# A change to a kernel

A Trainium2 kernel in Tile. Each change is traced through the code before it is run; then its result is given, and at the end why.

## The inputs

From the reference program:

~~~python
kernel_name = 'mk_gnn_preln_d1_gnn_r8_954763'
_drawn_inputs = setup_inputs
def setup_inputs(seed: int=0):
    np.random.seed(seed)
    _w = jnp.asarray
    def _rec_inputs():
        import jax
        import jax.numpy as jnp
        _gk = jax.random.key(seed)
        x = -0.000202 + 1 * jax.random.normal(jax.random.fold_in(_gk, 1), (12500, 128), jnp.float32)
        src = jax.random.randint(jax.random.fold_in(_gk, 2), (400000,), 0, 12500, jnp.int32)
        dst = jax.random.randint(jax.random.fold_in(_gk, 3), (400000,), 0, 12500, jnp.int32)
        _o = jnp.argsort(dst, stable=True)
        src = src[_o]
        dst = dst[_o]
        return (x, src, dst)
    x, src, dst = _rec_inputs()
    def _L0_gnn_setup():
        import jax, jax.numpy as jnp
        import numpy as np
        N_NODES = 6250
        N_EDGES = 100000
        DIM = 128
        BN_EPS = 1e-05
        key = jax.random.key(seed)
        ks = jax.random.split(key, 12)
        d = DIM
        s = 1.0 / np.sqrt(d)
        x = jax.random.normal(ks[0], (N_NODES, d), dtype=jnp.float32)
        edge_index = jax.random.randint(ks[1], (2, N_EDGES), 0, N_NODES, dtype=jnp.int64)
        W_msg = jax.random.uniform(ks[2], (d, d), jnp.float32, -s, s)
        b_msg = jax.random.uniform(ks[3], (d,), jnp.float32, -s, s)
        sa = 1.0 / np.sqrt(2 * d)
        W_att = jax.random.uniform(ks[4], (2 * d, 1), jnp.float32, -sa, sa)
        b_att = jax.random.uniform(ks[5], (1,), jnp.float32, -sa, sa)
        W_ih = jax.random.uniform(ks[6], (3 * d, d), jnp.float32, -s, s)
        b_ih = jax.random.uniform(ks[7], (3 * d,), jnp.float32, -s, s)
        W_hh = jax.random.uniform(ks[8], (3 * d, d), jnp.float32, -s, s)
        b_hh = jax.random.uniform(ks[9], (3 * d,), jnp.float32, -s, s)
        gamma = jnp.ones((d,), jnp.float32)
        beta = jnp.zeros((d,), jnp.float32)
        return {'x': x, 'edge_index': edge_index, 'W_msg': W_msg, 'b_msg': b_msg, 'W_att': W_att, 'b_att': b_att, 'W_ih': W_ih, 'b_ih': b_ih, 'W_hh': W_hh, 'b_hh': b_hh, 'gamma': gamma, 'beta': beta}
    _L0_gnn_all = _L0_gnn_setup()
    _L0_gnn_in = {k: v for k, v in _L0_gnn_all.items() if k in ('W_msg', 'b_msg', 'W_att', 'b_att', 'W_ih', 'b_ih', 'W_hh', 'b_hh', 'gamma', 'beta')}
    del _L0_gnn_all
    return {'x': x, 'src': src, 'dst': dst, 'L0_gnn_W_msg': _L0_gnn_in['W_msg'], 'L0_gnn_b_msg': _L0_gnn_in['b_msg'], 'L0_gnn_W_att': _L0_gnn_in['W_att'], 'L0_gnn_b_att': _L0_gnn_in['b_att'], 'L0_gnn_W_ih': _L0_gnn_in['W_ih'], 'L0_gnn_b_ih': _L0_gnn_in['b_ih'], 'L0_gnn_W_hh': _L0_gnn_in['W_hh'], 'L0_gnn_b_hh': _L0_gnn_in['b_hh'], 'L0_gnn_gamma': _L0_gnn_in['gamma'], 'L0_gnn_beta': _L0_gnn_in['beta']}
def setup_inputs(seed=0):
    import zlib
    import numpy as np
    out = dict(_drawn_inputs(seed))
    spreads = {'L0_gnn_gamma': (1.0, 0.2), 'L0_gnn_beta': (0.0, 0.1)}
    factors = {'L0_gnn_b_ih': 4.688, 'L0_gnn_b_hh': 4.889}
    for name, (base, spread) in spreads.items():
        noise = np.random.default_rng([zlib.crc32(name.encode()), seed]).standard_normal(out[name].shape)
        drawn = base * np.exp(spread * noise) if base else spread * noise
        out[name] = jnp.asarray(drawn.astype(out[name].dtype))
    for name, factor in factors.items():
        out[name] = (out[name] * factor).astype(out[name].dtype)
    return out
~~~

## The kernel

This version passes the check below. Lines that stand in the diff are not repeated here, as marked.

~~~python
from contextlib import ExitStack
import concourse.bass as bass
import concourse.tile as tile
# ... lines 4 to 9 stand in the diff
PSUM = bass.MemoryType.PSUM
DRAM = bass.MemoryType.DRAM
N = 12500
# ... lines 13 to 38 stand in the diff
    ident = const.tile([P, P], F32, name="ident")
    nc.vector.tensor_scalar(ident, jp, 0.0, None, op0=OP.is_equal)
# ... lines 41 to 125 stand in the diff
            nb = len(bl)
            xt = lp.tile([P, 4, D], F32, name="xt")
            full = n // P
            nc.sync.dma_start(xt[:, 0:full, :],
                              x[n0:n0 + full * P, :].rearrange("(t p) d -> p t d", p=P))
            if n % P:
                nc.sync.dma_start(xt[:n % P, full, :], x[n0 + full * P:n0 + n, :])
            mv = lp.tile([P, 4, 2], F32, name="mv")
            for j, k in bl:
                st = lp.tile([P, 6], F32, name="st")
                nc.vector.bn_stats(st[:k], xt[:k, j, :])
                nc.vector.bn_aggr(mv[:k, j, :], st[:k])
            rstd = lp.tile([P, 4, 1], F32, name="rstd")
            nmr = lp.tile([P, 4, 1], F32, name="nmr")
            for j0, j1, k in ((0, full, P), (full, nb, n % P)):
                if j0 == j1:
                    continue
                r = rstd[:k, j0:j1, :]
                nc.vector.tensor_scalar(r, mv[:k, j0:j1, 1:2], LN_EPS, None, op0=OP.add)
                nc.scalar.activation(r, r, AF.Sqrt)
                nc.vector.reciprocal(r, r)
                nc.vector.scalar_tensor_tensor(nmr[:k, j0:j1, :], mv[:k, j0:j1, 0:1], -1.0, r,
                                               op0=OP.mult, op1=OP.mult)
            ht = lp.tile([P, 4, D], F32, name="ht")
            pt = lps.tile([P, G], F32, name="pt")
            for j, k in bl:
# ... lines 152 to 200 stand in the diff
        nc.vector.tensor_mul(a[:, 0:1], a[:, 0:1], gb[:, 0:1])
        nc.vector.tensor_mul(a[:, 1:2], mv[:, 0:1], a[:, 0:1])
        nc.vector.tensor_sub(a[:, 1:2], gb[:, 1:2], a[:, 1:2])
        for g in range(NG):
            n0, n = group(g)
            full = n // P
            xr = pool.tile([P, 4, D], F32, name="xr")
            nc.sync.dma_start(xr[:, 0:full, :],
                              x[n0:n0 + full * P, :].rearrange("(t p) d -> p t d", p=P))
# ... lines 210 to 221 stand in the diff
            nc.vector.tensor_add(xr[:, 0:full, :], pt[:, 0:full, :], xr[:, 0:full, :])
            nc.scalar.dma_start(out[n0:n0 + full * P, :].rearrange("(t p) d -> p t d", p=P),
                                xr[:, 0:full, :])
            if n % P:
# ... lines 226 to 277 stand in the diff
    with tc.If(rv < E):
        with tc.tile_pool(name="sl", bufs=2) as sp, \
                tc.tile_pool(name="slp", bufs=1, space=PSUM) as sps:
            zero = sp.tile([P, D], F32, name="zero", bufs=1)
            nc.vector.memset(zero, 0.0)
            for r0 in range(0, N + P, P):
                k = min(P, N + P - r0)
                nc.sync.dma_start(aggd[r0:r0 + k, :], zero[:k])
            before = sp.tile([P, P], F32, name="before", bufs=1)
            nc.vector.tensor_scalar(before, jp, 0.0, None, op0=OP.is_lt)
            dump = sp.tile([P, 1], F32, name="dump", bufs=1)
            nc.gpsimd.iota(dump, pattern=[[0, 1]], base=N, channel_multiplier=1,
                           allow_small_or_imprecise_dtypes=True)
            with tc.For_i(0, E, P) as e0:
                si = sp.tile([P, 1], I32, name="si")
                di = sp.tile([P, 1], I32, name="di")
                with nc.allow_non_contiguous_dma(reason="one index per partition"):
                    nc.sync.dma_start(si, src[bass.ds(e0, P)].rearrange("(p o) -> p o", o=1))
                    nc.sync.dma_start(di, dst[bass.ds(e0, P)].rearrange("(p o) -> p o", o=1))
                gs = sp.tile([P, TW], F32, name="gs")
                gd = sp.tile([P, TW], F32, name="gd")
                ga = sp.tile([P, D], F32, name="ga")
                for t, tab, i in ((gs, table, si), (gd, table, di), (ga, aggd, di)):
                    nc.gpsimd.indirect_dma_start(
                        out=t, out_offset=None, in_=tab,
                        in_offset=bass.IndirectOffsetOnAxis(ap=i[:, 0:1], axis=0))
                att = sp.tile([P, 1], F32, name="att")
                nc.scalar.activation(att, gs[:, D:D + 1], AF.Sigmoid, bias=gd[:, D + 1:D + 2])
                nc.vector.tensor_scalar(gs[:, 0:D], gs[:, 0:D], att, None, op0=OP.mult)
                df = sp.tile([P, 1], F32, name="df")
                nc.vector.tensor_copy(df, di)
                db = sp.tile([P, P], F32, name="db")
                nc.vector.tensor_copy(db, df.to_broadcast([P, P]))
                pd = sps.tile([P, P], F32, name="pd")
                nc.tensor.transpose(pd, db, ident)
                eq = sp.tile([P, P], F32, name="eq")
                nc.vector.tensor_scalar(eq, pd, df, None, op0=OP.is_equal)
                pm = sps.tile([P, D], F32, name="pms")
                nc.tensor.matmul(pm, eq, gs[:, 0:D], start=True, stop=True)
                nc.vector.tensor_add(ga, pm, ga)
                nf = sp.tile([P, 1], F32, name="nf")
                nc.vector.scalar_tensor_tensor(db, eq, 1.0, before, op0=OP.mult, op1=OP.mult,
                                               accum_out=nf)
                dd = sp.tile([P, 1], F32, name="ddi")
                nc.vector.tensor_scalar(nf, nf, 1.0, None, op0=OP.min)
                nc.vector.tensor_sub(dd, dump, df)
                nc.vector.tensor_mul(dd, dd, nf)
                wi = sp.tile([P, 1], I32, name="wi")
                nc.vector.tensor_add(wi, dd, df)
                nc.gpsimd.indirect_dma_start(
                    out=aggd, out_offset=bass.IndirectOffsetOnAxis(ap=wi[:, 0:1], axis=0),
                    in_=ga, in_offset=None)
        with tc.tile_pool(name="sg", bufs=2) as sp, \
                tc.tile_pool(name="sgp", bufs=1, space=PSUM) as sps:
            for g in range(NG):
                n0, n = group(g)
                at = sp.tile([P, 4, D], F32, name="at")
                pt = sps.tile([P, G], F32, name="ptr")
                for j, k in blocks(n):
                    nc.sync.dma_start(at[:k, j, :], aggd[n0 + j * P:n0 + j * P + k, :])
                    nc.tensor.transpose(pt[:, j * P:j * P + k], at[:k, j, :], ident[:k, :k])
                agg = sp.tile([P, G], F32, name="agg2")
                nc.vector.tensor_copy(agg[:, :n], pt[:, :n])
                gru(sp, sps, g, agg[:, :n])
            finish(sp, sps)
_INS = ["x", "src", "dst", "L0_gnn_W_msg", "L0_gnn_b_msg", "L0_gnn_W_att", "L0_gnn_b_att", "L0_gnn_W_ih",
        "L0_gnn_b_ih", "L0_gnn_W_hh", "L0_gnn_b_hh", "L0_gnn_gamma", "L0_gnn_beta"]
def kernel(**inputs):
    import numpy as _np
    import concourse.bacc as _bacc
    import concourse.tile as _tile
    from concourse.bass_utils import run_bass_kernel_spmd as _run
    nc = _bacc.Bacc("TRN2", target_bir_lowering=False, num_devices=1)
    arrays, args = {}, []
    for name in _INS:
# ... lines 353 to 358 stand in the diff
    r = _run(nc, [arrays], core_ids=[0])
    return r.results[0]["out_0"]
~~~

## The check

Each version is built for the chip and then run in the instruction-level simulator with its race detector on. The run must end, and the outputs must be finite and agree with the reference within bounds. A version can fail by a data race, a semaphore race, a deadlock, NaN or inf, wrong values, a read of memory that it has not written, or a refusal by the build. The simulator fills memory that was never written with NaN and refuses most reads of bytes that still belong to an earlier tile. Tile gives a tile its slot at its first write; tiles of one tag take their slots in the order in which the code first writes them, while other ready work may be reordered; a deadlock over slots is found when the kernel is built. The race detector takes semaphore waits and drains, with what follows from them, as order. Queue order serves between TensorE's matmuls and transposes, except in the row-tile case below; on another engine it does not order a compute instruction's write after an earlier compute instruction's read, whatever the distance. It also counts as data races, when nothing orders them, two engines on one PSUM bank and 32-partition quadrant, reads included; two matmuls from different row tiles of one tiling mode into one bank and quadrant; and two Pool instructions in which different Q7 cores both read or both write the same 16 partitions, the cores being counted from each operand's start partition. A wait on an engine's compute instruction covers its earlier compute instructions. Most reads of SBUF or PSUM bytes last written under another tensor's name are refused, padding included.

## Change 1, to the kernel above

~~~diff
--- before.py
+++ after.py
@@ -4,6 +4,7 @@
 from concourse import mybir
 from concourse._compat import with_exitstack
 F32 = mybir.dt.float32
+BF16 = mybir.dt.bfloat16
 I32 = mybir.dt.int32
 AF = mybir.ActivationFunctionType
 OP = mybir.AluOpType
@@ -13,26 +14,40 @@
 D = 128
 E = 400000
 P = 128
+NB = -(-N // P)
+NBF = N // P
+REM = N - NBF * P
 NCH = E // P
 G = 512
 NG = -(-N // G)
-W = 128
-TW = 132
+TW = 130
 LN_EPS = 1e-5
 BN_EPS = 1e-5
-PER = N / NCH
+PER = N // NCH
+XB = 44
+D0 = XB * P
+SL = 64
+NT0 = -(-(P // PER * XB + 47) // P)
+W = 96
+C0 = (D0 - W // 2) // PER
+T0 = C0 // P
+NT = NCH // P
+RT = NCH - NT * P
+HH = NB // 2
+NSTEP = 16
 def win0(c):
-    return min(max(int(PER) * c + 2 - W // 2, 0), N - W)
+    return min(max(PER * c + 2 - W // 2, D0), N - W)
 def rows(ap, offset, dims):
     return bass.AP(tensor=ap.tensor, offset=ap.offset + offset, ap=dims)
 @with_exitstack
 def gnn_kernel(ctx: ExitStack, tc: tile.TileContext, x, src, dst, w_msg, b_msg, w_att, b_att,
-               w_ih, b_ih, w_hh, b_hh, gamma, beta, out):
+               w_ih, b_ih, w_hh, b_hh, gamma, beta, pairs, out):
     nc = tc.nc
     const = ctx.enter_context(tc.tile_pool(name="const", bufs=1))
-    keep = ctx.enter_context(tc.tile_pool(name="keep", bufs=1))
     dram = ctx.enter_context(tc.tile_pool(name="dram", bufs=1, space=DRAM))
     table = dram.tile([N, TW], F32, name="table")
+    hTd = dram.tile([P, N], F32, name="hTd")
+    hnd = dram.tile([P, N], F32, name="hnd")
     aggd = dram.tile([N + P, D], F32, name="aggd")
     jp = const.tile([P, P], I32, name="jp")
     nc.gpsimd.iota(jp, pattern=[[1, P]], base=0, channel_multiplier=-1)
@@ -41,85 +56,127 @@
     iota_w = const.tile([P, W], F32, name="iota_w")
     nc.gpsimd.iota(iota_w, pattern=[[1, W]], base=0, channel_multiplier=0,
                    allow_small_or_imprecise_dtypes=True)
-    ones = const.tile([P, P], F32, name="ones")
-    nc.vector.memset(ones, 1.0)
+    ilo = const.tile([P, P, 2], BF16, name="ilo")
+    nc.gpsimd.iota(ilo, pattern=[[1, P], [0, 2]], base=1, channel_multiplier=0,
+                   allow_small_or_imprecise_dtypes=True)
+    ihi = const.tile([P, NB, 2], BF16, name="ihi")
+    nc.gpsimd.iota(ihi, pattern=[[P, NB], [0, 2]], base=0, channel_multiplier=0,
+                   allow_small_or_imprecise_dtypes=True)
+    onec = const.tile([P, 1], F32, name="onec")
+    nc.vector.memset(onec, 1.0)
     wcat = const.tile([P, TW], F32, name="wcat")
     bcat = const.tile([P, TW], F32, name="bcat")
-    nc.vector.memset(wcat, 0.0)
     nc.vector.memset(bcat, 0.0)
-    nc.sync.dma_start(wcat[:, 0:D], w_msg)
-    nc.sync.dma_start(wcat[:, D:D + 1], w_att[0:D, :])
-    nc.sync.dma_start(wcat[:, D + 1:D + 2], w_att[D:2 * D, :])
-    nc.sync.dma_start(bcat[:, 0:D], rows(b_msg, 0, [[0, P], [1, D]]))
-    nc.sync.dma_start(bcat[:, D + 1:D + 2], rows(b_att, 0, [[0, P], [1, 1]]))
-    batt = bcat[:, D + 1:D + 2]
+    nc.scalar.dma_start(wcat[:, 0:D], w_msg)
+    nc.scalar.dma_start(wcat[:, D:D + 1], w_att[0:D, :])
+    nc.scalar.dma_start(wcat[:, D + 1:D + 2], w_att[D:2 * D, :])
+    nc.scalar.dma_start(bcat[:, 0:D], rows(b_msg, 0, [[0, P], [1, D]]))
+    nc.scalar.dma_start(bcat[:, D:D + 1], rows(b_att, 0, [[0, P], [1, 1]]))
     wa2 = const.tile([P, P], F32, name="wa2")
     nc.vector.tensor_copy(wa2, wcat[:, D + 1:D + 2].to_broadcast([P, P]))
-    wraw = const.tile([P, 6, D], F32, name="wraw")
-    nc.scalar.dma_start(wraw[:, 0:3, :], w_ih.rearrange("(g p) d -> p g d", p=P))
-    nc.scalar.dma_start(wraw[:, 3:6, :], w_hh.rearrange("(g p) d -> p g d", p=P))
     braw = const.tile([P, 6], F32, name="braw")
     gb = const.tile([P, 2], F32, name="gb")
-    with nc.allow_non_contiguous_dma(reason="a few vectors"):
-        nc.scalar.dma_start(braw[:, 0:3], b_ih.rearrange("(g p) -> p g", p=P))
-        nc.scalar.dma_start(braw[:, 3:6], b_hh.rearrange("(g p) -> p g", p=P))
-        nc.scalar.dma_start(gb[:, 0:1], rows(gamma, 0, [[1, P], [1, 1]]))
-        nc.scalar.dma_start(gb[:, 1:2], rows(beta, 0, [[1, P], [1, 1]]))
     brz = const.tile([P, 2], F32, name="brz")
-    nc.vector.tensor_add(brz, braw[:, 0:2], braw[:, 3:5])
     wT = const.tile([P, 6, P], F32, name="wT")
-    hT = keep.tile([P, N], F32, name="hT")
-    hn = keep.tile([P, N], F32, name="hn")
-    dloc = keep.tile([P, NCH], F32, name="dloc")
-    sidx = keep.tile([P, NCH], I32, name="sidx")
-    stats = keep.tile([P, NG, 6], F32, name="stats")
-    cnt = keep.tile([P, 2], F32, name="cnt")
-    okay = keep.tile([1, 1], I32, name="okay")
+    stats = const.tile([P, NG, 6], F32, name="stats")
+    NCNT = XB // 4 + 1
+    cnt = const.tile([P, NCNT], F32, name="cnt")
+    okay = const.tile([1, 1], I32, name="okay")
+    tab = const.tile([P, NB, TW], F32, name="tab")
+    lh = const.tile([P, XB, 2, SL], BF16, name="lh")
+    dloc = const.tile([P, NCH - C0], F32, name="dloc")
+    sidx = const.tile([P, NCH - C0], I32, name="sidx")
     def group(g):
         return g * G, min(G, N - g * G)
     def blocks(n):
         return [(j, min(P, n - j * P)) for j in range(-(-n // P))]
-    with tc.tile_pool(name="edges", bufs=1) as ep, \
-            tc.tile_pool(name="eps", bufs=3, space=PSUM) as eps:
-        NT = NCH // P
-        RT = NCH - NT * P
-        with tc.tile_pool(name="wps", bufs=2, space=PSUM) as wps:
-            for i in range(6):
-                t = wps.tile([P, P], F32, name="t")
-                nc.tensor.transpose(t, wraw[:, i, :], ident)
-                nc.vector.tensor_copy(wT[:, i, :], t)
-        w0 = ep.tile([P, NCH], F32, name="w0")
-        nc.gpsimd.iota(w0, pattern=[[int(PER), NCH]], base=2 - W // 2, channel_multiplier=0,
+    with tc.tile_pool(name="edges", bufs=1) as ep, tc.tile_pool(name="ell", bufs=4) as lp4, \
+            tc.tile_pool(name="eps", bufs=2, space=PSUM) as eps, \
+            tc.tile_pool(name="ln", bufs=3) as lp, \
+            tc.tile_pool(name="lps", bufs=2, space=PSUM) as lps:
+        smp = ep.tile([P, NT0], I32, name="smp")
+        with nc.allow_non_contiguous_dma(reason="one in 128"):
+            nc.sync.dma_start(smp, rows(dst, 0, [[P, P], [P * P, NT0]]))
+        smf = ep.tile([P, NT0], F32, name="smf")
+        nc.vector.tensor_copy(smf, smp)
+        sbc = ep.tile([P, NT0 * P], F32, name="sbc")
+        for t0 in range(0, NT0, 4):
+            ps = eps.tile([P, 4 * P], F32, name="ps")
+            n = min(4, NT0 - t0)
+            for t in range(n):
+                nc.tensor.matmul(ps[:, t * P:(t + 1) * P],
+                                 smf[:, t0 + t:t0 + t + 1].to_broadcast([P, P]), ident,
+                                 start=True, stop=True)
+            nc.scalar.copy(sbc[:, t0 * P:(t0 + n) * P], ps[:, :n * P])
+        pcol = ep.tile([P, XB], F32, name="pcol")
+        nc.gpsimd.iota(pcol, pattern=[[P, XB]], base=0, channel_multiplier=1,
                        allow_small_or_imprecise_dtypes=True)
-        nc.vector.tensor_scalar(w0, w0, 0.0, float(N - W), op0=OP.max, op1=OP.min)
-        for name, e, eng in (("s", src, nc.sync), ("d", dst, nc.scalar)):
-            raw = ep.tile([P, NT + 1, P], I32, name=f"raw_{name}")
-            eng.dma_start(raw[:, 0:NT, :], rows(e, 0, [[P, P], [P * P, NT], [1, P]]))
-            eng.dma_start(raw[:RT, NT, :], rows(e, NT * P * P, [[P, RT], [1, P]]))
-            f = ep.tile([P, NT + 1, P], F32, name=f"f_{name}")
-            nc.vector.tensor_copy(f[:, 0:NT, :], raw[:, 0:NT, :])
-            nc.vector.tensor_copy(f[:RT, NT, :], raw[:RT, NT, :])
-            for t0 in range(0, NT + 1, 4):
-                ps = eps.tile([P, 4 * P], F32, name="ps")
-                n = 0
-                for t in range(t0, min(t0 + 4, NT + 1)):
-                    k = P if t < NT else RT
-                    nc.tensor.transpose(ps[:, n:n + k], f[:k, t, :], ident[:k, :k])
-                    n += k
-                c = slice(t0 * P, t0 * P + n)
-                if name == "s":
-                    nc.vector.tensor_copy(sidx[:, c], ps[:, :n])
-                else:
-                    nc.vector.tensor_sub(dloc[:, c], ps[:, :n], w0[:, c])
-        ge = ep.tile([P, NCH], F32, name="ge")
-        nc.vector.tensor_scalar(ge, dloc, 0.0, None, op0=OP.is_ge)
-        nc.vector.scalar_tensor_tensor(w0, dloc, float(W), ge, op0=OP.is_lt, op1=OP.mult,
-                                       accum_out=cnt[:, 0:1])
-        pc = eps.tile([P, 4 * P], F32, name="ps")
-        nc.tensor.matmul(pc[0:1, 0:1], cnt[:, 0:1], ones[:, 0:1], start=True, stop=True)
-        nc.vector.tensor_copy(okay, pc[0:1, 0:1])
-    with tc.tile_pool(name="ln", bufs=3) as lp, \
-            tc.tile_pool(name="lps", bufs=2, space=PSUM) as lps:
+        ones = ep.tile([P, P], F32, name="ones")
+        nc.vector.memset(ones, 1.0)
+        rowf = ep.tile([P, XB], F32, name="rowf")
+        rowi = ep.tile([P, XB], I32, name="rowi")
+        offf = ep.tile([P, XB], F32, name="offf")
+        offi = ep.tile([P, XB], I32, name="offi")
+        base = ep.tile([P, XB], F32, name="base")
+        nc.gpsimd.iota(base, pattern=[[P // PER, XB]], base=-16, channel_multiplier=0,
+                       allow_small_or_imprecise_dtypes=True)
+        nc.vector.tensor_scalar(base, base, -1.0, None, op0=OP.max)
+        for q0 in range(0, XB, 11):
+            q = slice(q0, min(q0 + 11, XB))
+            for b in range(q.start, q.stop):
+                k0, k1 = max(32 * b - 15, 0), 32 * b + 47
+                junk = lp4.tile([P, P], F32, name="junk")
+                nc.vector.scalar_tensor_tensor(junk[:, :k1 - k0], sbc[:, k0:k1], pcol[:, b:b + 1],
+                                               ones[:, :k1 - k0], op0=OP.is_lt, op1=OP.mult,
+                                               accum_out=rowf[:, b:b + 1])
+            nc.vector.tensor_add(rowf[:, q], rowf[:, q], base[:, q])
+            nc.vector.tensor_scalar(rowf[:, q], rowf[:, q], 0.0, None, op0=OP.max)
+            nc.vector.tensor_copy(rowi[:, q], rowf[:, q])
+            for b in range(q.start, q.stop):
+                rt = lp4.tile([P, P], I32, name="rt", bufs=12)
+                nc.gpsimd.indirect_dma_start(
+                    out=rt, out_offset=None, in_=dst.rearrange("(r c) -> r c", c=P),
+                    in_offset=bass.IndirectOffsetOnAxis(ap=rowi[:, b:b + 1], axis=0))
+                junk = lp4.tile([P, P], F32, name="junk")
+                nc.vector.scalar_tensor_tensor(junk, rt, pcol[:, b:b + 1], ones,
+                                               op0=OP.is_lt, op1=OP.mult,
+                                               accum_out=offf[:, b:b + 1])
+            nc.vector.scalar_tensor_tensor(offf[:, q], rowf[:, q], float(P), offf[:, q],
+                                           op0=OP.mult, op1=OP.add)
+            nc.vector.tensor_scalar(offf[:, q], offf[:, q], float(E - SL), 2.0,
+                                    op0=OP.min, op1=OP.mult)
+            nc.vector.tensor_copy(offi[:, q], offf[:, q])
+        stack = ep.tile([P, SL], F32, name="stack")
+        nc.vector.tensor_add(stack, ident[:, 0:SL], ident[:, SL:P])
+        diag = []
+        for i in range(2):
+            t = ep.tile([P, 4, 2, P], F32, name=f"diag{i}")
+            nc.vector.memset(t, 0.0)
+            diag.append(t)
+        for b0 in range(0, XB, 4):
+            raw = lp4.tile([P, 4, SL, 2], I32, name="raw")
+            for j in range(4):
+                nc.gpsimd.indirect_dma_start(
+                    out=raw[:, j, :, :].rearrange("p s t -> p (s t)"), out_offset=None, in_=pairs,
+                    in_offset=bass.IndirectOffsetOnAxis(ap=offi[:, b0 + j:b0 + j + 1], axis=0))
+            hit = lp4.tile([P, 4, SL], F32, name="hit")
+            nc.vector.scalar_tensor_tensor(
+                hit, raw[:, :, :, 1], 0.0, pcol[:, b0:b0 + 4, None].to_broadcast([P, 4, SL]),
+                op0=OP.add, op1=OP.is_equal, accum_out=cnt[:, b0 // 4:b0 // 4 + 1])
+            lo = lp4.tile([P, 4, SL], I32, name="lo")
+            nc.vector.tensor_scalar(lo, raw[:, :, :, 0], P - 1, None, op0=OP.bitwise_and)
+            dg = diag[b0 // 4 % 2]
+            for h in range(2):
+                r = slice(h * SL, (h + 1) * SL)
+                nc.vector.scalar_tensor_tensor(dg[r, :, 0, r], lo[r], 1.0, hit[r],
+                                               op0=OP.add, op1=OP.mult)
+                nc.vector.tensor_sub(dg[r, :, 1, r], raw[r, :, :, 0], lo[r])
+            ps = eps.tile([P, 4 * P], F32, name="ps")
+            for j in range(8):
+                nc.tensor.matmul(ps[:, j * SL:(j + 1) * SL], dg[:, j // 2, j % 2, :], stack,
+                                 start=True, stop=True)
+            nc.vector.tensor_copy(lh[:, b0:b0 + 4, :, :].rearrange("p b t s -> p (b t s)"), ps)
+        nc.vector.memset(tab[:, NBF, :], 0.0)
         for g in range(NG):
             n0, n = group(g)
             bl = blocks(n)
@@ -152,49 +209,102 @@
                 nc.scalar.activation(ht[:k, j, :], xt[:k, j, :], AF.Relu,
                                      bias=nmr[:k, j, :], scale=rstd[:k, j, :])
                 nc.tensor.transpose(pt[:, j * P:j * P + k], ht[:k, j, :], ident[:k, :k])
-            nc.scalar.copy(hT[:, n0:n0 + n], pt[:, :n])
-            tb = lp.tile([P, 4, TW], F32, name="tb")
+            hT = lp.tile([P, G], F32, name="hT")
+            nc.scalar.copy(hT[:, :n], pt[:, :n])
+            nc.scalar.dma_start(hTd[:, n0:n0 + n], hT[:, :n])
+            b0 = n0 // P
             for j0 in range(0, nb, 2):
                 pm = lps.tile([P, 2, TW], F32, name="pm")
                 for j, k in bl[j0:j0 + 2]:
-                    nc.tensor.matmul(pm[:k, j - j0, :], hT[:, n0 + j * P:n0 + j * P + k], wcat,
+                    nc.tensor.matmul(pm[:k, j - j0, :], hT[:, j * P:j * P + k], wcat,
                                      start=True, stop=True)
                 ks = [k for _, k in bl[j0:j0 + 2]]
                 if len(set(ks)) == 1:
-                    nc.vector.tensor_add(tb[:ks[0], j0:j0 + len(ks), :], pm[:ks[0], :len(ks), :],
+                    nc.vector.tensor_add(tab[:ks[0], b0 + j0:b0 + j0 + len(ks), :],
+                                         pm[:ks[0], :len(ks), :],
                                          bcat[:ks[0], None, :].to_broadcast([ks[0], len(ks), TW]))
                 else:
                     for j, k in bl[j0:j0 + 2]:
-                        nc.vector.tensor_add(tb[:k, j, :], pm[:k, j - j0, :], bcat[:k, :])
+                        nc.vector.tensor_add(tab[:k, b0 + j, :], pm[:k, j - j0, :], bcat[:k, :])
             nc.scalar.dma_start(table[n0:n0 + full * P, :].rearrange("(t p) d -> p t d", p=P),
-                                tb[:, 0:full, :])
+                                tab[:, b0:b0 + full, :])
             if n % P:
-                nc.scalar.dma_start(table[n0 + full * P:n0 + n, :], tb[:n % P, full, :])
+                nc.scalar.dma_start(table[n0 + full * P:n0 + n, :], tab[:n % P, b0 + full, :])
+        w0 = ep.tile([P, NCH - C0], F32, name="w0")
+        nc.gpsimd.iota(w0, pattern=[[PER, NCH - C0]], base=PER * C0 + 2 - W // 2,
+                       channel_multiplier=0, allow_small_or_imprecise_dtypes=True)
+        nc.vector.tensor_scalar(w0, w0, float(D0), float(N - W), op0=OP.max, op1=OP.min)
+        for name, e, eng in (("s", src, nc.sync), ("d", dst, nc.sync)):
+            nt = NT - T0
+            raw = ep.tile([P, nt + 1, P], I32, name="raw_e")
+            eng.dma_start(raw[:, 0:nt, :], rows(e, T0 * P * P, [[P, P], [P * P, nt], [1, P]]))
+            eng.dma_start(raw[:RT, nt, :], rows(e, NT * P * P, [[P, RT], [1, P]]))
+            f = ep.tile([P, nt + 1, P], F32, name="f_e")
+            nc.vector.tensor_copy(f[:, 0:nt, :], raw[:, 0:nt, :])
+            nc.vector.tensor_copy(f[:RT, nt, :], raw[:RT, nt, :])
+            for t0 in range(0, nt + 1, 4):
+                ps = eps.tile([P, 4 * P], F32, name="ps")
+                n = 0
+                for t in range(t0, min(t0 + 4, nt + 1)):
+                    k = P if t < nt else RT
+                    nc.tensor.transpose(ps[:, n:n + k], f[:k, t, :], ident[:k, :k])
+                    n += k
+                c = (T0 + t0) * P - C0
+                o = max(0, -c)
+                cs = slice(c + o, c + n)
+                if name == "s":
+                    nc.vector.tensor_copy(sidx[:, cs], ps[:, o:n])
+                else:
+                    nc.vector.tensor_sub(dloc[:, cs], ps[:, o:n], w0[:, cs])
+        ge = ep.tile([P, NCH - C0], F32, name="ge")
+        nc.vector.tensor_scalar(ge, dloc, 0.0, None, op0=OP.is_ge)
+        nc.vector.scalar_tensor_tensor(w0, dloc, float(W), ge, op0=OP.is_lt, op1=OP.mult,
+                                       accum_out=cnt[:, NCNT - 1:NCNT])
+        tot = ep.tile([P, 1], F32, name="tot")
+        nc.vector.tensor_reduce(tot, cnt, axis=mybir.AxisListType.X, op=OP.add)
+        pc = eps.tile([P, 4 * P], F32, name="ps")
+        nc.tensor.matmul(pc[0:1, 0:1], tot, onec, start=True, stop=True)
+        nc.vector.tensor_copy(okay, pc[0:1, 0:1])
+        wraw = ep.tile([P, 6, D], F32, name="wraw")
+        nc.scalar.dma_start(wraw[:, 0:3, :], w_ih.rearrange("(g p) d -> p g d", p=P))
+        nc.scalar.dma_start(wraw[:, 3:6, :], w_hh.rearrange("(g p) d -> p g d", p=P))
+        with nc.allow_non_contiguous_dma(reason="a few vectors"):
+            nc.scalar.dma_start(braw[:, 0:3], b_ih.rearrange("(g p) -> p g", p=P))
+            nc.scalar.dma_start(braw[:, 3:6], b_hh.rearrange("(g p) -> p g", p=P))
+            nc.scalar.dma_start(gb[:, 0:1], rows(gamma, 0, [[1, P], [1, 1]]))
+            nc.scalar.dma_start(gb[:, 1:2], rows(beta, 0, [[1, P], [1, 1]]))
+        nc.vector.tensor_add(brz, braw[:, 0:2], braw[:, 3:5])
+        for i in range(6):
+            t = eps.tile([P, 4 * P], F32, name="ps")
+            nc.tensor.transpose(t[:, :P], wraw[:, i, :], ident)
+            nc.vector.tensor_copy(wT[:, i, :], t[:, :P])
     def gru(pool, psum, g, agg):
         n0, n = group(g)
-        h = hT[:, n0:n0 + n]
-        ps = [psum.tile([P, G], F32, name=f"g{i}") for i in range(4)]
-        for i in range(2):
-            nc.tensor.matmul(ps[i][:, :n], wT[:, 3 + i, :], h, start=True, stop=False)
-            nc.tensor.matmul(ps[i][:, :n], wT[:, i, :], agg, start=False, stop=True)
-        nc.tensor.matmul(ps[3][:, :n], wT[:, 5, :], h, start=True, stop=True)
-        nc.tensor.matmul(ps[2][:, :n], wT[:, 2, :], agg, start=True, stop=True)
+        h = pool.tile([P, G], F32, name="gh")[:, :n]
+        nc.sync.dma_start(h, hTd[:, n0:n0 + n])
+        def gate(wi, wh):
+            ps = psum.tile([P, G], F32, name="gp")[:, :n]
+            if wh is not None:
+                nc.tensor.matmul(ps, wT[:, wh, :], h, start=True, stop=wi is None)
+            if wi is not None:
+                nc.tensor.matmul(ps, wT[:, wi, :], agg, start=wh is None, stop=True)
+            return ps
         r = pool.tile([P, G], F32, name="r")[:, :n]
         z = pool.tile([P, G], F32, name="z")[:, :n]
-        nc.scalar.activation(r, ps[0][:, :n], AF.Sigmoid, bias=brz[:, 0:1])
-        nc.scalar.activation(z, ps[1][:, :n], AF.Sigmoid, bias=brz[:, 1:2])
-        nc.vector.scalar_tensor_tensor(r, ps[3][:, :n], braw[:, 5:6], r, op0=OP.add, op1=OP.mult)
-        nc.vector.tensor_add(r, ps[2][:, :n], r)
+        nc.scalar.activation(r, gate(0, 3), AF.Sigmoid, bias=brz[:, 0:1])
+        nc.vector.scalar_tensor_tensor(r, gate(None, 5), braw[:, 5:6], r, op0=OP.add, op1=OP.mult)
+        nc.vector.tensor_add(r, gate(2, None), r)
         nc.scalar.activation(r, r, AF.Tanh, bias=braw[:, 2:3])
-        d = pool.tile([P, G], F32, name="dd")[:, :n]
-        nc.vector.tensor_sub(d, h, r)
-        nc.vector.tensor_mul(d, d, z)
-        nc.vector.tensor_add(hn[:, n0:n0 + n], d, r)
-        nc.vector.bn_stats(stats[:, g, :], hn[:, n0:n0 + n])
+        nc.scalar.activation(z, gate(1, 4), AF.Sigmoid, bias=brz[:, 1:2])
+        nc.vector.tensor_sub(h, h, r)
+        nc.vector.tensor_mul(h, h, z)
+        nc.vector.tensor_add(h, h, r)
+        nc.vector.bn_stats(stats[:, g, :], h)
+        nc.sync.dma_start(hnd[:, n0:n0 + n], h)
     def finish(pool, psum):
-        mv = pool.tile([P, 2], F32, name="bmv")
+        mv = pool.tile([P, 2], F32, name="bmv", bufs=1)
         nc.vector.bn_aggr(mv, stats)
-        a = pool.tile([P, 2], F32, name="ba")
+        a = pool.tile([P, 2], F32, name="ba", bufs=1)
         nc.vector.tensor_scalar(a[:, 0:1], mv[:, 1:2], BN_EPS, None, op0=OP.add)
         nc.scalar.activation(a[:, 0:1], a[:, 0:1], AF.Sqrt)
         nc.vector.reciprocal(a[:, 0:1], a[:, 0:1])
@@ -210,12 +320,8 @@
             if n % P:
                 nc.sync.dma_start(xr[:n % P, full, :], x[n0 + full * P:n0 + n, :])
             y = pool.tile([P, G], F32, name="y")
-            if g % 2:
-                nc.vector.tensor_scalar(y[:, :n], hn[:, n0:n0 + n], a[:, 0:1], a[:, 1:2],
-                                        op0=OP.mult, op1=OP.add)
-            else:
-                nc.scalar.activation(y[:, :n], hn[:, n0:n0 + n], AF.Identity,
-                                     bias=a[:, 1:2], scale=a[:, 0:1])
+            nc.sync.dma_start(y[:, :n], hnd[:, n0:n0 + n])
+            nc.scalar.activation(y[:, :n], y[:, :n], AF.Identity, bias=a[:, 1:2], scale=a[:, 0:1])
             pt = psum.tile([P, 4, P], F32, name="py")
             for j, k in blocks(n):
                 nc.tensor.transpose(pt[:k, j, :], y[:, j * P:j * P + k], ident)
@@ -226,52 +332,121 @@
                 k = n % P
                 nc.vector.tensor_add(xr[:k, full, :], pt[:k, full, :], xr[:k, full, :])
                 nc.scalar.dma_start(out[n0 + full * P:n0 + n, :], xr[:k, full, :])
-    with tc.tile_pool(name="main", bufs=3) as mp, tc.tile_pool(name="gath", bufs=16) as gp, \
-            tc.tile_pool(name="aps", bufs=3, space=PSUM) as aps, \
-            tc.tile_pool(name="gps", bufs=1, space=PSUM) as gps:
-        AW = G + W
-        a2 = {}
-        def load_a2(g):
-            n0 = g * G
-            n = min(AW, N - n0)
-            a2[g] = mp.tile([P, AW], F32, name="a2")
-            for q in range(0, n, G):
-                m = min(G, n - q)
-                pa = gps.tile([P, G], F32, name="pa")
-                nc.tensor.matmul(pa[:, :m], wa2, hT[:, n0 + q:n0 + q + m], start=True, stop=True)
-                nc.scalar.activation(a2[g][:, q:q + m], pa[:, :m], AF.Identity, bias=batt)
-        last = {}
-        for c in range(NCH):
-            for g in range(win0(c) // G, (win0(c) + W - 1) // G + 1):
-                last[g] = c
-        acc = {}
-        for c in range(NCH):
-            v = win0(c)
-            g0, g1 = v // G, (v + W - 1) // G
-            if g0 not in a2:
-                load_a2(g0)
-            gt = gp.tile([P, TW], F32, name="gt")
-            nc.gpsimd.indirect_dma_start(
-                out=gt, out_offset=None, in_=table,
-                in_offset=bass.IndirectOffsetOnAxis(ap=sidx[:, c:c + 1], axis=0))
-            sg = gp.tile([P, W], F32, name="sg")
-            nc.scalar.activation(sg, a2[g0][:, v - g0 * G:v - g0 * G + W], AF.Sigmoid,
-                                 bias=gt[:, D:D + 1])
-            nc.vector.scalar_tensor_tensor(sg, iota_w, dloc[:, c:c + 1], sg,
-                                           op0=OP.is_equal, op1=OP.mult)
-            for g in range(g0, g1 + 1):
-                lo, hi = max(v, g * G), min(v + W, g * G + G)
-                first = g not in acc
-                if first:
-                    acc[g] = aps.tile([P, G], F32, name="acc")
-                nc.tensor.matmul(acc[g][:, lo - g * G:hi - g * G], gt[:, 0:D], sg[:, lo - v:hi - v],
-                                 start=first, stop=last[g] == c, skip_group_check=True)
-            for g in (g0, g1) if g1 > g0 else (g0,):
-                if last[g] == c:
-                    n = group(g)[1]
-                    agg = mp.tile([P, G], F32, name="agg")
-                    nc.scalar.copy(agg[:, :n], acc[g][:, :n])
-                    gru(mp, gps, g, agg[:, :n])
+    with tc.tile_pool(name="main", bufs=1) as mp, tc.tile_pool(name="gath", bufs=8) as gp, \
+            tc.tile_pool(name="half", bufs=3) as hp, tc.tile_pool(name="hot", bufs=18) as op, \
+            tc.tile_pool(name="cps", bufs=2, space=PSUM) as cps, \
+            tc.tile_pool(name="gps", bufs=2, space=PSUM) as gps, \
+            tc.tile_pool(name="mps", bufs=1, space=PSUM) as mps:
+        def counted():
+            a2 = {}
+            hot = {}
+            att = {}
+            acc = {}
+            agg = {}
+            for k in range(2 * XB + 2):
+                for t in range(NSTEP):
+                    b, h = divmod(k, 2)
+                    if b < XB:
+                        if (h, t) == (0, 0):
+                            hb = mp.tile([P, P], F32, name="hb", bufs=2)
+                            nc.sync.dma_start(hb, hTd[:, b * P:(b + 1) * P])
+                            a2[b] = mps.tile([P, P], F32, name="a2d")
+                            nc.tensor.matmul(a2[b], wa2, hb, start=True, stop=True)
+                        if t == 0:
+                            att[k] = hp.tile([P, P // 4, HH, 4], F32, name="att")
+                        for i in range(HH * t // NSTEP, HH * (t + 1) // NSTEP):
+                            s = h * HH + i
+                            nc.scalar.activation(
+                                att[k][:, :, i, :], a2[b].rearrange("p (q f) -> p q f", f=4),
+                                AF.Sigmoid, bias=tab[:, s, D:D + 1])
+                    b, h = divmod(k - 2, 2)
+                    if b >= 0:
+                        if (h, t) == (0, 0):
+                            acc[b] = mps.tile([P, P], F32, name="dacc")
+                        for i in range(HH * t // NSTEP, HH * (t + 1) // NSTEP):
+                            s = h * HH + i
+                            nc.tensor.matmul(acc[b].rearrange("p (q f) -> p q f", f=4),
+                                             tab[:, s, 0:D], att[k - 2][:, :, i, :],
+                                             start=s == 0, stop=s == NB - 1)
+                        if (h, t) == (1, NSTEP - 1):
+                            g = b * P // G
+                            if g not in agg:
+                                agg[g] = mp.tile([P, G], F32, name="aggc")
+                            o = b * P - g * G
+                            nc.vector.tensor_copy(agg[g][:, o:o + P], acc[b])
+                            if o + P == G:
+                                gru(mp, mps, g, agg[g])
+                    b, h = divmod(k - 1, 2)
+                    if 0 <= b < XB:
+                        i0 = 4 * t
+                        if h == 0:
+                            ol = op.tile([P, 2, P, 2], BF16, name="ol")
+                            oh = op.tile([P, 2, NB, 2], BF16, name="oh")
+                            for o, io, j, n in ((ol, ilo, 0, P), (oh, ihi, 1, NB)):
+                                nc.vector.tensor_tensor(
+                                    o, io[:, None, :, :].to_broadcast([P, 2, n, 2]),
+                                    lh[:, b, j, i0:i0 + 4].rearrange("p (a o f) -> p a o f", a=2, o=1)
+                                    .to_broadcast([P, 2, n, 2]), op=OP.is_equal)
+                            hot[t] = ol, oh
+                        ol, oh = hot[t]
+                        c = cps.tile([P, 8, HH], F32, name="c")
+                        for j in range(8):
+                            r = slice(j // 4 * SL, j // 4 * SL + SL)
+                            u, f = divmod(j % 4, 2)
+                            nc.tensor.matmul(c[:, j, :], ol[r, u, :, f],
+                                             oh[r, u, h * HH:(h + 1) * HH, f], start=True, stop=True)
+                        av = att[k - 1].rearrange("p (e q) s f -> p q e s f", e=2)[:, t]
+                        nc.vector.tensor_mul(
+                            av, c.rearrange("p (e f) s -> p e s f", e=2), av)
+                    yield
+        def gathered():
+            last = {}
+            for c in range(C0, NCH):
+                for g in range(win0(c) // G, (win0(c) + W - 1) // G + 1):
+                    last[g] = c
+            acc = {}
+            a2, s = None, -G
+            for c in range(C0, NCH):
+                v = win0(c)
+                g0, g1 = v // G, (v + W - 1) // G
+                if v + W > s + G:
+                    s = v
+                    n = min(G, N - s)
+                    hw = mp.tile([P, G], F32, name="hw")
+                    nc.sync.dma_start(hw[:, :n], hTd[:, s:s + n])
+                    a2 = mps.tile([P, G], F32, name="a2g")
+                    nc.tensor.matmul(a2[:, :n], wa2, hw[:, :n], start=True, stop=True)
+                gt = gp.tile([P, TW], F32, name="gt")
+                nc.gpsimd.indirect_dma_start(
+                    out=gt, out_offset=None, in_=table,
+                    in_offset=bass.IndirectOffsetOnAxis(ap=sidx[:, c - C0:c - C0 + 1], axis=0))
+                sg = gp.tile([P, W], F32, name="sg", bufs=4)
+                nc.scalar.activation(sg, a2[:, v - s:v - s + W], AF.Sigmoid, bias=gt[:, D:D + 1])
+                nc.vector.scalar_tensor_tensor(sg, iota_w, dloc[:, c - C0:c - C0 + 1], sg,
+                                               op0=OP.is_equal, op1=OP.mult)
+                for g in range(g0, g1 + 1):
+                    lo, hi = max(v, g * G), min(v + W, g * G + G)
+                    first = g not in acc
+                    if first:
+                        acc[g] = gps.tile([P, G], F32, name="acc")
+                    nc.tensor.matmul(acc[g][:, lo - g * G:hi - g * G], gt[:, 0:D],
+                                     sg[:, lo - v:hi - v], start=first, stop=last[g] == c,
+                                     skip_group_check=True)
+                for g in (g0, g1) if g1 > g0 else (g0,):
+                    if last[g] == c:
+                        n = group(g)[1]
+                        ag = mp.tile([P, G], F32, name="agg")
+                        nc.vector.tensor_copy(ag[:, :n], acc[g][:, :n])
+                        gru(mp, mps, g, ag[:, :n])
+                yield
+        na, nb = (2 * XB + 2) * NSTEP, NCH - C0
+        cs, gs = counted(), gathered()
+        done = 0
+        for i in range(nb):
+            next(gs)
+            while done < na * (i + 1) // nb:
+                next(cs)
+                done += 1
     with tc.tile_pool(name="fin", bufs=4) as fp, tc.tile_pool(name="fps", bufs=4, space=PSUM) as fps:
         finish(fp, fps)
     rv = nc.values_load(okay[0:1, 0:1], min_val=0, max_val=E)
@@ -353,6 +528,9 @@
         a = _np.ascontiguousarray(inputs[name])
         arrays[f"in_{name}"] = a
         args.append(nc.dram_tensor(f"in_{name}", a.shape, mybir.dt.from_np(a.dtype), kind="ExternalInput").ap())
+    pairs = _np.ascontiguousarray(_np.stack([inputs["src"], inputs["dst"]], axis=-1).reshape(-1, 1))
+    arrays["in_pairs"] = pairs
+    args.append(nc.dram_tensor("in_pairs", pairs.shape, mybir.dt.from_np(pairs.dtype), kind="ExternalInput").ap())
     args.append(nc.dram_tensor("out_0", (N, D), F32, kind="ExternalOutput").ap())
     with _tile.TileContext(nc) as tc:
         gnn_kernel(tc, *args)
~~~

### Trace

1. Hunks in order.
- Constants: `TW=130`, `W=96`, `PER=4`, `XB=44`, `D0=5632`, `SL=64`, `NB=98`, `HH=49`, `NT0=ceil(1455/128)=12`, `C0=5584//4=1396`, `T0=10`, `NT=24`, `RT=53`.
- `hT` and `hn` move to DRAM tiles `hTd`, `hnd`; a new input `pairs` appears.
- New const tiles: `ilo`, `ihi` (bf16), `tab`, `lh`, `cnt[P,12]`. `b_att` moves to column D of `bcat`.
- Edge phase: sampled search over `dst`, gathers from `pairs`, matmuls into `eps` tag `ps`; pools `ln` and `lps` now open beside it.
- Layer-norm writes `tab` and `hTd`; `sidx` and `dloc` start at chunk `C0`.
- `gru` takes one PSUM tag `gp`, loads `h` from `hTd`, stores to `hnd`; `finish` reads `hnd`.
- Main phase: `counted()` and `gathered()` interleaved; PSUM pools `cps`, `gps`, `mps`.
- Host: `pairs` has shape (800000, 1).

2. PSUM banks. Edge phase: `ps` 2 banks, `pt` 2, `pm` ([P,2,130] fp32 = 1040 B, one bank) 2, total 6. Main phase: `c` is 8×49×4 = 1568 B, 2 slots; `acc` 2; `mps` holds `a2d`, `dacc`, `gp`, `a2g`, one each. Total 8 of 8, which fits. The fallback `sgp` shrinks to `ptr`, `gp`, `py`.

3. SBUF bytes per partition. Const: `tab` 98×130×4 = 50960, `lh` 11264, `dloc` and `sidx` 1729×4 = 6916 each, `wT` 3072, the remainder about 5000; sum about 84.1 KB.
- Edge phase: `sbc` 6144, `diag` 8192, `w0` and `ge` 13832, `raw_e` and `f_e` 15360, `wraw` 3072, small tiles 1700; `ell` 2048+6144+8192+4096+4096 = 24576; `ln` about 18700. With const about 176 KB.
- Main phase: `att` 32×49×4×4 = 25088 ×3 = 75264; `hot` (1024+784)×18 = 32544; `gath` 4160+1536; `main` 1024+6×2048 = 13312. With const about 210,900 B.
The Trainium skill, "SBUF — State Buffer", gives about 208 KiB usable, so the small const tiles are added exactly: `jp` 512, `ident` 512, `iota_w` 384, `ilo` 512, `ihi` 392, `wcat` 520, `bcat` 520, `wa2` 512, `stats` 600, and `onec`, `braw`, `gb`, `brz`, `cnt`, `okay` 96 together; 4560. Const = 83,688. Main = 126,816. Total 210,504, leaving about 2,300 B. Padding to 32 B over roughly 60 tiles stays near 1 KB. It fits narrowly.

4. First reads. `wcat` loses its memset, but three DMAs cover columns 0..129. `tab[:, 97, :]` is zeroed before the group with 84 rows fills it, so `tab[:, s, ...]` for s=97 is written on all partitions. `dg` is zeroed whole and only its diagonal halves are rewritten. `hb` reads `hTd` columns up to 5632, written by the layer-norm loop. `cnt` columns 0..10 come from `hit`, column 11 from the `w0` pass. Each has a writer ahead of it.

5. Index ranges. `smp` reaches 127×128 + 11×16384 = 196,480 < E. For b=43, `k1` = 1423 ≤ 1536; for b=0, `k0`=0 and `base` = −1, clamped to row 0. `offf` is capped at 2×(E−64), and 128 elements from there end at 800,000. For `sidx`: t0=0 gives c = 1280−1396 = −116, o=116, slice 0..396; t0=12 gives c=1420, n=128+128+53=309, end 1729. All within bounds.

6. bf16 exactness. `lo+1` lies in 0..128. `src − lo` is a multiple of 128 up to 97×128, seven significant bits. Both are exact, as are `ilo` (1..128) and `ihi`.

7. Slot use in `counted()`. `hot[t]` for t=0..15 is written at k=2b+1 and read again at k=2b+2. At k=3 (b=1) the first new tiles take slots 17 and 18, and older ones are already released. `att[k]` is written at k, scaled at k+1, consumed at k+2: three live, `bufs=3`. At k+3 the new write waits on matmuls of step k+2, traced earlier. `gp` with one slot: every `gate` result is read by the same statement that receives it. `gh`, `r`, `z` are shared by both generators, but a `gru` call is traced whole, without a `yield` inside. No cycle over slots shows here.

8. The counting matmuls. `c = cps.tile([P, 8, HH], F32)` is one tile inside one 2 KiB bank. The loop:
`r = slice(j // 4 * SL, j // 4 * SL + SL)`
`nc.tensor.matmul(c[:, j, :], ol[r, u, :, f], oh[r, u, ..., f], start=True, stop=True)`
First use, k=1, t=0 (b=0, h=0):
- j=0..3: operands on partitions 0..63, K=64, M=128, output columns 0..195, partitions 0..127.
- j=4..7: operands on partitions 64..127, output columns 196..391, partitions 0..127.
The Trainium skill, "TensorE: Matmul & The Clock Gate", states that the row of the tile position follows the operands' start partition, and that matmuls in distinct row groups run concurrently. So j=3 sits on row tile 0 and j=4 on row tile 64, both in the 64×128 mode.

9. Is there an order between j=3 and j=4? They are neighbours on TensorE. Both read only `ol` and `oh`, which VectorE completed before j=0, so j=4 has no data reason to wait on anything that follows j=3. No drain or other-engine instruction stands between them; the `tensor_mul` on `av` reads `c` only after j=7. Two TensorE writes into one tile get queue order alone, and the check does not accept queue order across row tiles. The Trainium skill, "PSUM — Partial Sum Buffer", states that different row tiles cannot use one bank at the same time, and that two such writes into one bank and quadrant raise the collision error; disjoint columns do not separate them. Both writes cover all four quadrants of the bank. The pair is unordered, and it recurs at every t for k=1..88.

10. Remaining places. Accumulation bits: each `c` matmul has `start=True, stop=True`, so cleared bits cost nothing. `dacc` runs s=0..97 in a bank of its own, first flag at s=0. In `gathered()`, `acc[g]` has one `start`, and later columns overwrite on clear bits; `win0` clamps at 5632 = 11×512, so group 11 starts cleanly. The ragged matmuls of the layer-norm all start at partition 0, a single row tile. `a2g` is read only by ScalarE. `nc.vector.tensor_sub(dg[r, :, 1, r], raw[r, ...], lo[r])` has both inputs on the same start partition. Whether the builder accepts a 128-element gather from the (800000, 1) tensor `pairs` is not something the Trainium skill says, and the verdict does not rest on it.

11. Weighing. Space fits with little margin (step 3), so a refusal stays possible but is not shown by the sums. Reads, indices and slots close. The row-tile pair of steps 8 and 9 is present on every schedule and is met at k=1 of `counted()`, early in the main phase and before any output is compared. The forecast is a data race on the PSUM bank of `c`.

Verdict before the run: it fails with a data race (chance of passing: 7 in 100).

### Result

The version failed with a data race.

~~~text
PsumBankConflict: PSUM bank conflict (core 0): PE WRITE(c_2294) and the earlier PE WRITE(c_2294) both use PSUM bank 0, partitions 0-31, and nothing orders them: the earlier instruction is PE instruction #234 and engine PE is only synchronized with PE instructions through #221. PSUM collision: two Tensor Engine matmuls from different row tiles (stationary operands at SBUF partitions 0 and 64, tiling mode 64x128) write the same PSUM bank quadrant (partitions 0-127 and 0-127) without ordering. The PE array runs different row tiles of one tiling mode concurrently; on trn2 this is NRT error 1004 (PSUM_COLLISION) at 4 or more fp32 columns per matmul and silently wrong sums at 1-2 columns.
Prior Instruction I-2298 :  PE Matmult out=[dt.float32@c_2294_set+147:[[392, 128], [1, 49]]] in=[dt.bfloat16@oh_2291_set+197:[[392, 64], [2, 49]], dt.bfloat16@ol_2290_set+257:[[512, 64], [2, 128]]] start_tensor_calc=True stop_tensor_calc=True tile_size=(64, 128) tile_position=(0, 0) ldweights=False 
Current Instruction I-2299 :  PE Matmult out=[dt.float32@c_2294_set+196:[[392, 128], [1, 49]]] in=[dt.bfloat16@oh_2291_set+25088:[[392, 64], [2, 49]], dt.bfloat16@ol_2290_set+32768:[[512, 64], [2, 128]]] start_tensor_calc=True stop_tensor_calc=True tile_size=(64, 128) tile_position=(64, 0) ldweights=False 
~~~

## Trying a fix

Steps 8 and 9 found it: I-2298 is `j=3` (offset 147, row tile 0) and I-2299 is `j=4` (offset 196, row tile 64), both writing bank 0 of `c_2294`. Here each row tile gets its own bank; halving `cps` slots per tag keeps the total of eight.

~~~diff
--- before.py
+++ after.py
@@ -335,5 +335,5 @@
     with tc.tile_pool(name="main", bufs=1) as mp, tc.tile_pool(name="gath", bufs=8) as gp, \
             tc.tile_pool(name="half", bufs=3) as hp, tc.tile_pool(name="hot", bufs=18) as op, \
-            tc.tile_pool(name="cps", bufs=2, space=PSUM) as cps, \
+            tc.tile_pool(name="cps", bufs=1, space=PSUM) as cps, \
             tc.tile_pool(name="gps", bufs=2, space=PSUM) as gps, \
             tc.tile_pool(name="mps", bufs=1, space=PSUM) as mps:
@@ -390,13 +390,14 @@
                             hot[t] = ol, oh
                         ol, oh = hot[t]
-                        c = cps.tile([P, 8, HH], F32, name="c")
-                        for j in range(8):
-                            r = slice(j // 4 * SL, j // 4 * SL + SL)
-                            u, f = divmod(j % 4, 2)
-                            nc.tensor.matmul(c[:, j, :], ol[r, u, :, f],
-                                             oh[r, u, h * HH:(h + 1) * HH, f], start=True, stop=True)
-                        av = att[k - 1].rearrange("p (e q) s f -> p q e s f", e=2)[:, t]
-                        nc.vector.tensor_mul(
-                            av, c.rearrange("p (e f) s -> p e s f", e=2), av)
+                        for e in range(2):
+                            c = cps.tile([P, 4, HH], F32, name=f"c{e}")
+                            r = slice(e * SL, e * SL + SL)
+                            for j in range(4):
+                                u, f = divmod(j, 2)
+                                nc.tensor.matmul(c[:, j, :], ol[r, u, :, f],
+                                                 oh[r, u, h * HH:(h + 1) * HH, f],
+                                                 start=True, stop=True)
+                            av = att[k - 1][:, e * NSTEP + t, :, :]
+                            nc.vector.tensor_mul(av, c.rearrange("p f s -> p s f"), av)
                     yield
         def gathered():
~~~

Tags `c0` and `c1` take one bank each, so each bank sees one row tile, and a later step's write waits for the `tensor_mul` that read the slot. PSUM stays at 2+2+4 banks and SBUF is unchanged. Index `e * NSTEP + t` selects the same 4 columns as the old view. One slot per tag adds no cycle. The main risk is a second fault, in values or ordering, later in the main phase. Chance of passing: 76 in 100.

The patched version passed the check.

The run confirms that separate `c0` and `c1` tiles remove the reported conflict and that values and slots pass; the patched version was not run on a chip. This is a cure: within this loop each tag takes matmuls from one row tile. It gives up the second slot, so the next step's matmuls into a tag wait for the `tensor_mul` that reads it, and each step has two such multiplies. The printed code shows no other place to mend.

## Why change 1 failed

The deciding rule is in the Trainium skill, "PSUM — Partial Sum Buffer": different row tiles may not use one bank at once, and software must order them. A chip would be harmed: error 1004 comes from 4 fp32 columns per matmul, and these matmuls have 49. The kernel before the change had no counting matmuls: its printed matmuls and transposes all take operands from partition 0, so they share one row tile and queue order served.

The trace in hindsight. Steps 8 and 9 decided it.

Three details were false, none affecting the outcome. Step 3 gave "small tiles 1700"; they total 48+48+176+512+5×176+256+4 = 1924 B. Step 6 said "`lo+1` lies in 0..128"; it lies in 1..128, and 0 arises only after the product with `hit`. Step 4 spoke of "the group with 84 rows"; the last group has 12500 − 24×512 = 212 rows, and it is its last block, number 97, that has 84.

The padding figure in step 3, "near 1 KB", was a guess. The patched version keeps the SBUF tiles and built and ran, which settles that the space suffices, that no slot cycle of step 7 exists and that the builder accepts the `pairs` gather. The trace named no second fault, and the run showed none.

To carry over. When a change adds matmuls with K below 128 whose operands start at different partitions, such as 0 and 64, list the PSUM tile each one writes. Two row tiles of one tiling mode writing one bank and quadrant need separate tiles, or a wait or an explicit drain between them; disjoint columns and queue order do not separate them.
